# A change to a kernel

A Trainium2 kernel in raw Bass. Each change is traced through the code before it is run; then its result is given, and at the end why.

## The inputs

From the reference program:

~~~python
kernel_name = 'mk_flamingo_gated_d2_seqx_r4_b286a4'
~~~

The reference program's inputs, by name, type and shape:

~~~text
x: float32 [4, 1024, 256]
ctx_1024: float32 [4, 77, 256]
mask_BxS_ff1: float32 [4, 1024]
mask_BxS2_ik0: int32 [4, 77]
g_xattn: float32 [2]
g_ffn: float32 [2]
L0_xattn_Ws: float32 [256, 256]
L0_xattn_W: float32 [256, 256]
L0_xattn_w: float32 [256, 1]
L0_xattn_b: float32 [1, 256]
L0_xattn_Wcw: float32 [1, 256]
L0_xattn_bcw: float32 [1]
L0_xattn_Wcb: float32 [1, 256]
L0_xattn_bcb: float32 [1]
L0_ffn_W: float32 [256, 256]
L0_ffn_b: float32 [256]
L0_ffn_lora_down: float32 [4, 100]
L0_ffn_lora_up: float32 [50, 4]
L0_ffn_down_aux: float32 [100, 256]
L0_ffn_up_aux: float32 [256, 50]
L1_xattn_Wq: float32 [256, 256]
L1_xattn_bq: float32 [256]
L1_xattn_Wk: float32 [256, 256]
L1_xattn_bk: float32 [256]
L1_xattn_Wv: float32 [256, 256]
L1_xattn_bv: float32 [256]
L1_xattn_Wo: float32 [256, 256]
L1_xattn_bo: float32 [256]
L1_ffn_router_w: float32 [16, 256]
L1_ffn_bias: float32 [16]
L1_ffn_gate_w: float32 [16, 256, 256]
L1_ffn_up_w: float32 [16, 256, 256]
L1_ffn_down_w: float32 [16, 256, 256]
L1_ffn_sh_gate_w: float32 [256, 512]
L1_ffn_sh_up_w: float32 [256, 512]
L1_ffn_sh_down_w: float32 [512, 256]
~~~

## The kernel

This version passes the check below. Parts that the changes do not touch are left out, as marked.

~~~python
from contextlib import ExitStack
import numpy as np
import concourse.bass as bass
from concourse import mybir
F32 = mybir.dt.float32
F16 = mybir.dt.float16
I32 = mybir.dt.int32
ALU = mybir.AluOpType
ACT = mybir.ActivationFunctionType
AX = mybir.AxisListType.X
P = 128
D = 256
KC = D // P
B, S, TXT = 4, 1024, 77
TOK = 512
NT = TOK // P
STEPS = B * S // TOK
# ... lines 18 to 20 left out
PAIRS = HC * TXT
# ... lines 22 to 24 left out
GRP = -(-TXT // 4)
# ... lines 26 to 28 left out
NEG = -1e30
SCALE = 2.5
EPS = 1e-5
# ... lines 32 to 44 stand in the diff
        self.const, self.r, self.half = const, r, const % HALVES
    def at(self, per, k):
        return self.const * per + k if self.r is None else self.r * (2 * per) + (self.const * per + k)
    def batch_at(self, per, k):
        return self.batch() * per + k if self.r is None else self.r * per + (self.const // 2 * per + k)
    def batch(self):
        return self.const // 2 if self.r is None else self.r + self.const // 2
    def index(self):
        return self.const if self.r is None else self.r * 2 + self.const
class Chain:
    def __init__(self, eng, sem):
        self.eng, self.sem, self.n, self.per, self.at = eng, sem, 0, None, None
    def begin(self, at):
        self.at, self.n = at, 0
    def end(self):
        assert self.per in (None, self.n)
        self.per = self.n
    def link(self, ins):
        ins.then_inc(self.sem, 1)
        self.n += 1
        self.eng.wait_ge(self.sem, self.at(self.per or 0, self.n))
def build(nc, a, out):
    ctx = ExitStack()
    with ctx:
        ctx.enter_context(nc.allow_non_contiguous_dma(reason="small vectors and matrices, once"))
        def sb(name, shape, dt=F32):
            return ctx.enter_context(nc.sbuf_tensor(name, shape, dt))
        def sem(name):
            return ctx.enter_context(nc.semaphore(name))
# ... lines 74 to 76 left out
        down = sb("down", [P, 3, 2, KC, D], F16)
        W0h, W0l, W1h, W1l, Wqh, Wql, Wkh, Wkl, Wvh, Wvl, Woh, Wol = (
            sb(n, [P, KC, D], F16) for n in ("W0h", "W0l", "W1h", "W1l", "Wqh", "Wql",
                                             "Wkh", "Wkl", "Wvh", "Wvl", "Woh", "Wol"))
# ... lines 81 to 86 left out
        text_bias = sb("text_bias", [P, KC, B * TXT])
        scan_norm = sb("scan_norm", [P, 2, 2, NT])
        text_now = sb("text_now", [P, KC, TXT])
# ... lines 90 to 93 left out
        ctxT_hi, ctxT_lo = sb("ctxT_hi", [P, KC, B * TXT], F16), sb("ctxT_lo", [P, KC, B * TXT], F16)
        gains = sb("gains", [P, 4])
        bcol = sb("bcol", [P, KC])
# ... lines 97 to 106 left out
        xT_hi, xT_lo = sb("xT_hi", [P, KC, TOK], F16), sb("xT_lo", [P, KC, TOK], F16)
        eT_hi, eT_lo = sb("eT_hi", [P, 2, KC, TOK], F16), sb("eT_lo", [P, 2, KC, TOK], F16)
# ... lines 109 to 113 left out
        qT_hi, qT_lo = sb("qT_hi", [P, KC, TOK], F16), sb("qT_lo", [P, KC, TOK], F16)
# ... lines 115 to 121 left out
        hid_hi, hid_lo = sb("hid_hi", [P, 4, TOK], F16), sb("hid_lo", [P, 4, TOK], F16)
# ... lines 123 to 128 left out
        ctxT = work[:, 0:KC * B * TXT].rearrange("p (k t) -> p k t", k=KC)
# ... lines 130 to 149 left out
        rank_a = work[:, 0:512].bitcast(F16).rearrange("p (t e f) -> p t e f", t=NT, e=E)
        rank_b = work[:, 1024:1536].bitcast(F16).rearrange("p (t e f) -> p t e f", t=NT, e=E)
        rs = work[:, 2048:2048 + 11 * NT * E].rearrange("p (r t e) -> p r t e", r=11, t=NT)
# ... lines 153 to 160 stand in the diff
        psU = ctx.enter_context(nc.psum_tensor("psU", [P, 2, 512], F32))
        psY = ctx.enter_context(nc.psum_tensor("psY", [P, 2, D], F32))
        RHO = 2
        consts = sem("consts")
        x_loaded = sem("x_loaded")
        xscan_loaded = sem("xscan_loaded")
        stored = [sem("stored0"), sem("stored1")]
# ... lines 168 to 174 stand in the diff
            sem(n) for n in ("setup_pe", "setup_dve", "setup_act", "setup_chain", "pool_chain"))
        ctx8_ready, kv_ps, kv_hi, kv_lo, kv_chain = (
            sem(n) for n in ("ctx8_ready", "kv_ps", "kv_hi", "kv_lo", "kv_chain"))
        xn_scan, xT_scan, hi_scan, lo_scan = (sem(n) for n in ("xn_scan", "xT_scan", "hi_scan", "lo_scan"))
        feat_ready = sem("feat_ready")
# ... lines 180 to 185 left out
        h_ready = sem("h_ready")
        rho_part = sem("rho_part")
        rhoT_ready, rho_ps = sem("rhoT_ready"), sem("rho_ps")
        sm_sub, sm_exp = sem("sm_sub"), sem("sm_exp")
# ... lines 190 to 198 left out
        logit_ps, score_ready = sem("logit_ps"), sem("score_ready")
# ... lines 200 to 209 left out
        def expert(e, what):
            if e < E:
                return w256(a[f"L1_ffn_{what}_w"][e])
            s = e - E
            if what == "down":
# ... lines 215 to 231 stand in the diff
            if e >= 0:
                return ex, e
            return (Step(ex.const - 1, ex.r), e + EX) if ex.const else None
# ... lines 235 to 241 left out
        def kv_stage(i, sc, st):
            if st is None:
                return (sc, i - KV0) if sc and sc.const == 0 else (None, 0)
            return (st, i - KV) if st.half == 0 and st.const else (None, 0)
# ... lines 246 to 254 left out
        def _(sp):
            def load_x(st):
                if st.const:
                    sp.wait_ge(xn_ready, st.at(3, -2))
                sp.dma_start(xin[:, :, :], xv[st.index()]).then_inc(x_loaded, 16)
            def load_scan(st):
                if st.const:
                    sp.wait_ge(xn_scan, st.at(1, 0))
                sp.dma_start(xscan[:, :, :], xv[st.index()]).then_inc(xscan_loaded, 16)
            load_scan(Step(0))
            sp.dma_start(ctx_rows[0:TXT], a["ctx_1024"].rearrange("b t d -> t b d")).then_inc(text_loaded, 16)
            sp.dma_start(Ws, w256(a["L0_xattn_Ws"])).then_inc(text_loaded, 16)
            sp.dma_start(wcol[:, :], a["L0_xattn_w"].rearrange("(k p) o -> p (k o)", p=P)).then_inc(text_loaded, 16)
            sp.dma_start(bcol[:, :], a["L0_xattn_b"].rearrange("o (k p) -> p (k o)", p=P)).then_inc(text_loaded, 16)
            smalls = ["L0_xattn_W", "L0_ffn_W", "L1_xattn_Wk", "L1_xattn_Wv", "L1_xattn_Wq", "L1_xattn_Wo"]
            for n, name in enumerate(smalls):
                dst = small_stage[n].rearrange("p (k d) -> p k d", k=KC)
                sp.dma_start(dst, w256(a[name])).then_inc(small_loaded[n], 16)
            for n, name in enumerate(("Wcw", "Wcb")):
                sp.dma_start(wc_cols[:, n, :], a[f"L0_xattn_{name}"].rearrange("o (k p) -> p (o k)", p=P)).then_inc(wc_loaded, 16)
            for n, name in enumerate(("bcw", "bcb")):
                sp.dma_start(bc_row[:, n:n + 1], a[f"L0_xattn_{name}"].partition_broadcast(P)).then_inc(wc_loaded, 16)
            sp.dma_start(mask_int, a["mask_BxS2_ik0"].partition_broadcast(P)).then_inc(wc_loaded, 16)
            sp.dma_start(up_rows, a["L0_ffn_up_aux"].rearrange("(c p) u -> p c u", p=P)).then_inc(lora_loaded, 16)
            sp.dma_start(lora_dT[0:100], a["L0_ffn_lora_down"].rearrange("r d -> d r")).then_inc(lora_loaded, 16)
            sp.dma_start(lora_uT[0:4], a["L0_ffn_lora_up"].rearrange("u r -> r u")).then_inc(lora_loaded, 16)
            sp.dma_start(down_aux[0:100], a["L0_ffn_down_aux"]).then_inc(lora_loaded, 16)
            sp.dma_start(rw_rows[0:E], a["L1_ffn_router_w"].rearrange("e (k p) -> e k p", k=KC)).then_inc(lora_loaded, 16)
            for n, name in enumerate(("g_xattn", "g_ffn")):
                sp.dma_start(gains[:, 2 * n:2 * n + 2], a[name].partition_broadcast(P)).then_inc(rows_loaded, 16)
            for dst, name in ((bq, "L1_xattn_bq"), (bk, "L1_xattn_bk")):
                sp.dma_start(dst[:, :], a[name].rearrange("(k p) -> p k", p=P)).then_inc(rows_loaded, 16)
            for dst, name in ((b1_row, "L0_ffn_b"), (bo_row, "L1_xattn_bo"), (bv_row, "L1_xattn_bv"), (rbias, "L1_ffn_bias")):
# ... lines 288 to 318 stand in the diff
                    before = Step(ex.const - 1, ex.r)
                    sp.wait_ge(y_used, before.at(HID, HID))
# ... lines 321 to 336 stand in the diff
                sp.wait_ge(stored[h], 16 * B)
        @block.gpsimd
        def _(pool):
# ... lines 340 to 345 left out
            pool.wait_ge(text_loaded, 64)
            for k in range(KC):
                last = pool.tensor_tensor(wslide[:, k, 31:32], wslide[:, k, 31:32], wcol[:, k:k + 1], ALU.add)
            last.then_inc(consts, 1)
            cn.link(pool.memset(head_mask[:, :, :], 1.0))
            cn.link(pool.affine_select(out=head_mask[:, :, :], in_=head_mask[:, :, :], compare_op=ALU.is_ge, fill=0.0,
                                       base=0, pattern=[[-DH, HC], [0, TXT]], channel_multiplier=1))
            pool.affine_select(out=head_mask[:, :, :], in_=head_mask[:, :, :], compare_op=ALU.is_ge, fill=0.0,
                               base=DH - 1, pattern=[[DH, HC], [0, TXT]], channel_multiplier=-1).then_inc(consts, 1)
            cn.link(pool.memset(pair_mask[:, :, :, :], 1.0))
            cn.link(pool.affine_select(out=pair_mask[:, :, :, :], in_=pair_mask[:, :, :, :], compare_op=ALU.is_ge, fill=0.0,
                                       base=0, pattern=[[P, PCH], [-TXT, HC], [0, DH]], channel_multiplier=1))
            pool.affine_select(out=pair_mask[:, :, :, :], in_=pair_mask[:, :, :, :], compare_op=ALU.is_ge, fill=0.0,
                               base=TXT - 1, pattern=[[-P, PCH], [TXT, HC], [0, DH]], channel_multiplier=-1).then_inc(consts, 1)
            cn.link(pool.memset(head_sel[:, :, :, :], 0.0))
            pool.affine_select(out=head_sel[:, :, :, :], in_=head_sel[:, :, :, :], compare_op=ALU.not_equal, fill=1.0,
                               base=0, pattern=[[-HC, KC], [-1, HC], [0, TXT]], channel_multiplier=1).then_inc(consts, 1)
# ... lines 363 to 368 left out
            pool.memset(peakT[:, :], 0.0).then_inc(consts, 1)
            def slot(i, sc, st, ex):
# ... lines 371 to 377 stand in the diff
                if kst and 0 <= k0 < KVN:
                    for n in range(2 * k0, min(2 * (k0 + 1), 9)):
                        pool.wait_ge(kv_hi, kst.batch_at(9, n + 1))
                        lo, hi, src = kv_parts(n)
                        pool.tensor_tensor(lo, src, hi, ALU.subtract).then_inc(kv_lo, 1)
                if st is None:
                    return
                for m in range(2 * PCH):
                    if i == SCORE_SLOTS[m]:
# ... lines 387 to 393 stand in the diff
                for n, (lh, ll, rh, rl) in enumerate(terms):
                    pe.matmul(out_, lh, rh, start=n == 0, stop=False)
# ... lines 396 to 401 left out
            pe.wait_ge(text_loaded, 64)
            for b in range(B):
                for k in range(KC):
                    last = turn(psG[:, k, b * TXT:(b + 1) * TXT], ctx_rows[0:TXT, b, k * P:(k + 1) * P], TXT)
            last.then_inc(setup_pe, 1)
            pe.wait_ge(setup_dve, 1)
# ... lines 408 to 411 left out
            last.then_inc(setup_pe, 1)
            def setup_rest():
                pe.wait_ge(wc_loaded, 80)
                for n in range(2):
                    for k in range(KC):
                        last = pe.matmul(psG[:, n, 0:B * TXT], wc_cols[:, n, k:k + 1].to_broadcast([P, P]), ctxT[:, k, :],
                                         start=k == 0, stop=k == KC - 1)
                last.then_inc(setup_pe, 1)
                pe.wait_ge(lora_loaded, 80)
                for c in range(2):
                    pe.transpose(psY[0:50, 0, c * P:(c + 1) * P], up_rows[:, c, :], ident[:, :])
                for k in range(KC):
                    turn(psY[:, 1, 128 + k * E:128 + (k + 1) * E], rw_rows[0:E, k, :], E)
                pe.matmul(psF[0:4, 2, 0:D], lora_dT[0:100, :], down_aux[0:100, :], start=True, stop=True).then_inc(setup_pe, 1)
                pe.wait_ge(setup_dve, 4)
                pe.matmul(psF[0:50, 2, 0:D], lora_uT[0:4, 0:50], lora1[0:4, :], start=True, stop=True).then_inc(setup_pe, 1)
                pe.wait_ge(setup_dve, 5)
                pe.wait_ge(small_loaded[1], 16)
                wnat = small_stage[1].rearrange("p (o d) -> p o d", o=2)
                for k in range(KC):
                    pe.matmul(psU[:, k, 0:D], lora2[0:50, k * P:(k + 1) * P], up_auxT[0:50, :], start=True, stop=False)
                    for o in range(2):
                        last = pe.matmul(psU[:, k, o * P:(o + 1) * P], wnat[:, o, k * P:(k + 1) * P], ident[:, :],
                                         start=False, stop=o == 1)
                last.then_inc(setup_pe, 1)
            def gate_up(ex, q):
# ... lines 438 to 440 left out
                if ex.const == 0 and f == 0:
                    pe.wait_ge(split_done, 3 * e + 2)
# ... lines 443 to 448 left out
            def down_half(ex, e, hf):
# ... lines 450 to 454 left out
                for t in (2 * hf, 2 * hf + 1):
                    last = product(psY[:, t % 2], [(hid_hi[:, (2 * e + f) % 4, t * P:(t + 1) * P],
                                                    hid_lo[:, (2 * e + f) % 4, t * P:(t + 1) * P],
                                                    down[:, e % 3, 0, f], down[:, e % 3, 1, f]) for f in range(2)])
# ... lines 459 to 464 left out
            def rho_set(st, g, c):
                js = range(min(4, TXT - 4 * g))
                pe.wait_ge(h_ready, st.at(2 * TXT, 8 * g + (c + 1) * len(js)))
                for j in js:
                    n = 8 * g + c * len(js) + j
# ... lines 470 to 482 stand in the diff
                    for c in range(KC):
# ... lines 484 to 489 stand in the diff
                            if st.const == 0:
                                pe.wait_ge(consts, 2)
                            else:
# ... lines 493 to 499 stand in the diff
                    due = halves_at(ex, i)
                    if due:
# ... lines 502 to 504 left out
                if sc:
                    scan(i, sc)
                kst, k0 = kv_stage(i, sc, st)
# ... lines 508 to 514 stand in the diff
                        if n >= 2:
                            pe.wait_ge(kv_hi, kst.batch_at(9, n - 1))
                        if n < 4:
# ... lines 518 to 526 left out
                                                                      Wvh[:, k, :], Wvl[:, k, :]) for k in range(KC)])
                        last.then_inc(kv_ps, 1)
                if st is None:
# ... lines 530 to 547 stand in the diff
                    pe.wait_ge(lo_ready, st.at(8, 2))
                    for t in range(NT):
                        last = product(psF[:, t // 2, t % 2 * D:t % 2 * D + D],
                                       [(xT_hi[:, k, t * P:(t + 1) * P], xT_lo[:, k, t * P:(t + 1) * P],
# ... lines 552 to 554 left out
                if i == LN3T:
                    pe.wait_ge(xn_ready, st.at(3, 2))
                    transpose_x(xT_ps)
                if i == QPROJ:
                    pe.wait_ge(lo_ready, st.at(8, 4))
                    for c in range(KC):
                        product(psF[:, c], [(Wqh[:, k, c * P:(c + 1) * P], Wql[:, k, c * P:(c + 1) * P],
                                             xT_hi[:, k], xT_lo[:, k]) for k in range(KC)]).then_inc(q_ps, 1)
# ... lines 563 to 613 left out
                if i == WO:
                    pe.wait_ge(lo_ready, st.at(8, 6))
                    for t in range(NT):
                        last = product(psF[:, t // 2, t % 2 * D:t % 2 * D + D],
                                       [(xT_hi[:, k, t * P:(t + 1) * P], xT_lo[:, k, t * P:(t + 1) * P],
# ... lines 619 to 621 left out
                if i == LN4T:
                    pe.wait_ge(xn_ready, st.at(3, 3))
                    transpose_x(xT_ps)
                if i == ROUTE:
                    pe.wait_ge(lo_ready, st.at(8, 8))
                    for t in range(NT):
                        last = product(psF[:, 0, t * E:(t + 1) * E],
# ... lines 629 to 635 stand in the diff
        def _(act):
            def high_half(dst, ready, per, n, st, done):
# ... lines 638 to 649 stand in the diff
                        js = range(min(4, TXT - 4 * g))
                        if s >= 2:
                            act.wait_ge(rho_part, st.at(SETS, s - 1))
                        for j in js:
                            n = 8 * g + c * len(js) + j
                            act.activation(tanh_tiles[:, n % HRING], feat[:, c], ACT.Tanh,
                                           bias=text_now[:, c, 4 * g + j:4 * g + j + 1]).then_inc(h_ready, 1)
            def slot(i, sc, st, ex):
                if sc:
                    scan(i, sc)
                if ex:
                    if i % 3 > 0:
                        q = 2 * (i // 3) + i % 3 - 1
                        act.wait_ge(g_done, ex.at(HID, q + 1))
                        if q >= 4 or ex.const:
# ... lines 665 to 667 left out
                        act.copy(hid_hi[:, q % 4], tile3[:, q % 3]).then_inc(ghi_done, 1)
                    if i % 3 < 2:
                        q = 2 * (i // 3) + i % 3
                        act.wait_ge(gu_ps, ex.at(HID, q + 1))
                        if q >= 3 or ex.const:
                            act.wait_ge(glo_done, ex.at(HID, q - 2))
# ... lines 674 to 681 stand in the diff
                    act.wait_ge(sm_sub, st.at(1, 1))
                    act.activation(sm[:, 2], sm[:, 1], ACT.Exp).then_inc(sm_exp, 1)
                if i == FILM:
# ... lines 685 to 688 left out
                if i == LN2T:
                    high_half(xT_hi, xT_ps, 8, 0, st, hi_ready)
                if i == LN3T:
                    high_half(xT_hi, xT_ps, 8, 1, st, hi_ready)
                if i == QPROJ:
                    for c in range(KC):
                        act.wait_ge(q32_ready, st.at(2, c + 1))
                        act.copy(qT_hi[:, c], xn_t[:, c]).then_inc(q_hi, 1)
# ... lines 697 to 706 left out
                if i == OT:
                    high_half(xT_hi, xT_ps, 8, 2, st, hi_ready)
                if i == LN4T:
                    if st.const >= 2:
                        act.wait_ge(gu_ps, st.at(HID, -HID))
                    high_half(eT_hi[:, st.half], xT_ps, 8, 3, st, hi_ready)
                if i == ROUTE:
# ... lines 714 to 720 stand in the diff
            su.begin(lambda per, k: k)
            fr = Chain(dve, front_chain)
            sn = Chain(dve, scan_chain)
            kv = Chain(dve, kv_chain)
            def split(ch, hi, lo, src):
                ch.link(dve.tensor_copy(hi, src))
                return dve.tensor_tensor(lo, src, hi, ALU.subtract)
# ... lines 728 to 743 stand in the diff
                    d = dst.rearrange("p (j i) -> p i j", j=4)
                    op(d[:, 0:whole, :], src[:, 0:4 * whole].rearrange("p (i j) -> p i j", j=4))
                    su.link(op(d[:, whole, 0:TXT - 4 * whole], src[:, 4 * whole:TXT]))
                dve.wait_ge(setup_pe, 3)
                dve.wait_ge(wc_loaded, 80)
                for b in range(B):
                    for n, dst in enumerate((coef_w, coef_b)):
                        by_slot(dst[:, b], psG[:, n, b * TXT:(b + 1) * TXT], lambda d, s: dve.tensor_copy(d, s))
                    by_slot(text_mask[:, b], mask_int[:, b],
                            lambda d, s: dve.tensor_scalar(d, s, 1.0, -NEG, ALU.subtract, ALU.mult))
                dve.wait_ge(setup_pe, 4)
                dve.tensor_copy(up_auxT[0:50, :], psY[0:50, 0, :])
                split(su, RWh[:, :, :], RWl[:, :, :], psY[:, 1, 128:128 + KC * E].rearrange("p (k e) -> p k e", k=KC))
                dve.tensor_copy(lora1[0:4, :], psF[0:4, 2, 0:D]).then_inc(setup_dve, 1)
                dve.wait_ge(setup_pe, 5)
                dve.tensor_copy(lora2[0:50, :], psF[0:50, 2, 0:D]).then_inc(setup_dve, 1)
                for n, (hi, lo) in ((2, (Wkh, Wkl)), (3, (Wvh, Wvl)), (4, (Wqh, Wql)), (5, (Woh, Wol))):
                    dve.wait_ge(small_loaded[n], 16)
                    split(su, hi[:, :, :], lo[:, :, :], small_stage[n].rearrange("p (k d) -> p k d", k=KC))
                dve.wait_ge(setup_pe, 6)
                split(su, W1h[:, :, :], W1l[:, :, :], psU[:, :, 0:D]).then_inc(setup_dve, 1)
                dve.wait_ge(setup_act, 1)
                dve.wait_ge(rows_loaded, 128)
                dve.tensor_scalar(b1_row[:, :], b1_row[:, :], gains[:, 2:3], None, ALU.mult)
                dve.tensor_scalar(bo_row[:, :], bo_row[:, :], gains[:, 1:2], None, ALU.mult)
                dve.tensor_scalar(bq[:, :], bq[:, :], float(DH) ** -0.5, None, ALU.mult)
                su.link(dve.memset(combine[:, :, :, E:EX], 0.5))
                su.link(dve.tensor_scalar(combine[:, :, :, E:EX], combine[:, :, :, E:EX], gains[:, 3:4], None, ALU.mult))
# ... lines 772 to 785 stand in the diff
                for t in range(NT):
                    last = dve.bn_stats(stats[:, t, :], src[:, t, :])
                ch.link(last)
                dve.tensor_tensor(mean, stats[:, :, 1], stats[:, :, 4], ALU.add)
                dve.tensor_tensor(dif[:, :], stats[:, :, 1], stats[:, :, 4], ALU.subtract)
                ch.link(dve.tensor_tensor(veps[:, :], stats[:, :, 2], stats[:, :, 5], ALU.add))
                dve.tensor_scalar(mean, mean, 0.5, None, ALU.mult)
                dve.tensor_tensor(dif[:, :], dif[:, :], dif[:, :], ALU.mult)
                ch.link(dve.tensor_scalar(veps[:, :], veps[:, :], 1.0 / D, EPS, ALU.mult, ALU.add))
                ch.link(dve.scalar_tensor_tensor(out=veps[:, :], in0=dif[:, :], scalar=0.25, in1=veps[:, :],
                                                 op0=ALU.mult, op1=ALU.add))
            def inverse_root(ch, rstd):
                ch.link(dve.tensor_scalar(rstd.bitcast(I32), veps[:, :].bitcast(I32), -0.5, 1597463007.0,
                                          ALU.mult, ALU.add))
# ... lines 800 to 811 left out
            def low_half(hi, lo, ready, per, n, st, done):
                for c in range(KC):
                    dve.wait_ge(ready, st.at(per, 2 * n + c + 1))
                    dve.tensor_tensor(lo[:, c], psF[:, c], hi[:, c], ALU.subtract).then_inc(done, 1)
# ... lines 816 to 825 left out
            def route(part, st):
                score, biased = rs[:, 1], rs[:, 2]
                by = biased.rearrange("p t (g n) -> p t g n", g=NG)
                if part == 0:
                    dve.wait_ge(score_ready, st.at(1, 1))
# ... lines 831 to 860 left out
            def choose(st, score):
# ... lines 862 to 864 left out
                fr.link(dve.tensor_reduce(total, rs[:, 9], AX, ALU.add))
                fr.link(dve.tensor_scalar(total, total, 1e-20, None, ALU.add))
# ... lines 867 to 870 left out
            def add_y(ex, e, hf):
# ... lines 872 to 874 left out
                for t in (2 * hf, 2 * hf + 1):
                    xt = x[:, ex.half, t]
# ... lines 877 to 904 stand in the diff
                    due = halves_at(ex, i)
                    if due:
                        add_y(*due)
                    if k < 2:
                        q = 2 * e + k
                        dve.wait_ge(tanh_done, ex.at(HID, q + 1))
                        dve.scalar_tensor_tensor(out=tile3[:, q % 3], in0=tile3[:, q % 3], scalar=1.0, in1=psG[:, k],
                                                 op0=ALU.add, op1=ALU.mult).then_inc(v_done, 1)
                        dve.wait_ge(v_done, ex.at(HID, q + 1))
                        dve.tensor_tensor(tile3[:, q % 3], tile3[:, q % 3], psU[:, k], ALU.mult).then_inc(g_done, 1)
# ... lines 915 to 918 left out
                if sc:
                    scan(i, sc)
                kst, k0 = kv_stage(i, sc, st)
# ... lines 922 to 929 left out
                if kst and 0 <= k0 < KVN:
                    for n in range(2 * k0, min(2 * (k0 + 1), 9)):
                        lo, hi, tmp = kv_parts(n)
                        dve.wait_ge(kv_ps, kst.batch_at(9, n + 1))
                        if n >= 2:
                            dve.wait_ge(kv_lo, kst.batch_at(9, n - 1))
# ... lines 936 to 946 left out
                        dve.tensor_copy(hi, tmp).then_inc(kv_hi, 1)
# ... lines 948 to 953 left out
                if i == SOFT:
# ... lines 955 to 959 left out
                    dve.tensor_tensor(sm[:, 1], sm[:, 0], smax[:, :].unsqueeze(2).to_broadcast([P, NT, SL]),
                                      ALU.subtract).then_inc(sm_sub, 1)
# ... lines 962 to 1004 left out
                if i == QPROJ:
                    for c in range(KC):
                        dve.wait_ge(q_ps, st.at(2, c + 1))
                        dve.tensor_scalar(xn_t[:, c], psF[:, c], float(DH) ** -0.5, bq[:, c:c + 1], ALU.mult,
                                          ALU.add).then_inc(q32_ready, 1)
                    for c in range(KC):
                        dve.wait_ge(q_hi, st.at(2, c + 1))
                        dve.tensor_tensor(qT_lo[:, c], xn_t[:, c], qT_hi[:, c], ALU.subtract).then_inc(q_lo, 1)
# ... lines 1013 to 1035 left out
                if i == OT:
                    low_half(xT_hi, xT_lo, hi_ready, 8, 2, st, lo_ready)
                if i == WO:
                    for j in range(2):
                        dve.wait_ge(wo_ps, st.at(2, j + 1))
                        xj = xs[:, 2 * j:2 * j + 2].rearrange("p t d -> p (t d)")
                        last = dve.scalar_tensor_tensor(out=xj, in0=psF[:, j], scalar=gains[:, 1:2], in1=xj,
                                                        op0=ALU.mult, op1=ALU.add)
                    fr.link(last)
                if i == LN4T:
                    low_half(eT_hi[:, st.half], eT_lo[:, st.half], hi_ready, 8, 3, st, lo_ready)
                if ROUTE <= i < SLOTS:
# ... lines 1048 to 1054 stand in the diff
          "L0_xattn_Ws", "L0_xattn_W", "L0_xattn_w", "L0_xattn_b", "L0_xattn_Wcw", "L0_xattn_bcw",
          "L0_xattn_Wcb", "L0_xattn_bcb", "L0_ffn_W", "L0_ffn_b", "L0_ffn_lora_down", "L0_ffn_lora_up",
          "L0_ffn_down_aux", "L0_ffn_up_aux", "L1_xattn_Wq", "L1_xattn_bq", "L1_xattn_Wk", "L1_xattn_bk",
# ... lines 1058 to 1073 left out
~~~

## The check

Each version is built for the chip and then run in the instruction-level simulator with its race detector on. The run must end, and the outputs must be finite and agree with the reference within bounds. A version can fail by a data race, a semaphore race, a deadlock, NaN or inf, wrong values, a read of memory that it has not written, or a refusal by the build. The simulator fills memory that was never written with NaN and refuses most reads of bytes that still belong to an earlier tile.

## Change 1, to the kernel above

~~~diff
--- before.py
+++ after.py
@@ -32,13 +32,15 @@
 HRING = 8
 SETS = 2 * GRP
 SLOTS = 3 * EX
-LN1, LN1T, FEAT = 0, 3, 5
+NORM1, NORM1T, FEAT = 0, 3, 5
+PRELUDE = SLOTS - 1 - FEAT
 SOFT, FILM, KV, KVN, X1, LN2, LN2T, LIN, LN3, LN3T, QPROJ, PEAK, PEAKT, SCORES, PV, OT, WO, LN4, LN4T, ROUTE = (
     1, 4, 7, 5, 8, 9, 12, 14, 15, 18, 20, 22, 30, (31, 36), (35, 41), 42, 44, 45, 48, 50)
 PEAK_SLOTS = [PEAK + u for u in range(NT * KC)]
 SCORE_SLOTS = [first + k // 2 for first in SCORES for k in range(PCH)]
-BUSY = (SCORES[0], SCORES[0] + 1, SCORES[1], SCORES[1] + 1, OT, LN4T)
-TANH_SLOTS = [i for i in range(7, 53) if i not in BUSY]
+BUSY = (LN2T, LN3T, QPROJ, SCORES[0], SCORES[0] + 1, SCORES[0] + 2, SCORES[1], SCORES[1] + 1, OT, LN4T,
+        PRELUDE + NORM1T)
+TANH_SLOTS = [i for i in range(1, SLOTS - 2) if i not in BUSY]
 KV0 = 20
 class Step:
     def __init__(self, const, r=None):
@@ -153,8 +155,10 @@
         xn_t = xn[:, :, :].rearrange("p a b -> p (a b)").rearrange("p (c t) -> p c t", c=2)
         xn_o = xn[:, :, :].rearrange("p t (c h d) -> p c t h d", c=KC, h=HC)
         stage = [tile3[:, n, :] for n in range(3)]
-        stage2 = down[:, :, :, :, :].rearrange("p r a b c -> p r (a b c)")
-        small_stage = stage + [stage2[:, n, :].bitcast(F32) for n in range(3)]
+        stage += [down[:, n].rearrange("p a b c -> p (a b c)").bitcast(F32) for n in range(3)]
+        small_stage = [t[:, h].rearrange("p k t -> p (k t)").bitcast(F32) for t in (eT_hi, eT_lo) for h in range(2)]
+        small_stage += [t[:, :, :].rearrange("p k t -> p (k t)").bitcast(F32) for t in (qT_hi, qT_lo)]
+        RING = len(stage)
         down_tmp = [(hid_hi, hid_lo, n) for n in range(4)]
         psF = ctx.enter_context(nc.psum_tensor("psF", [P, 3, 512], F32))
         psG = ctx.enter_context(nc.psum_tensor("psG", [P, 2, 512], F32))
@@ -168,7 +172,7 @@
         text_loaded, wc_loaded, lora_loaded, rows_loaded = (
             sem(n) for n in ("text_loaded", "wc_loaded", "lora_loaded", "rows_loaded"))
         small_loaded = [sem(f"small_loaded{n}") for n in range(6)]
-        stage_loaded = [sem(f"stage_loaded{n}") for n in range(3)]
+        stage_loaded = [sem(f"stage_loaded{n}") for n in range(RING)]
         split_done = sem("split_done")
         down_stored = [sem(f"down_stored{n}") for n in range(4)]
         setup_pe, setup_dve, setup_act, setup_chain, pool_chain = (
@@ -215,17 +219,22 @@
                 return w256(a["L1_ffn_sh_down_w"][s * D:(s + 1) * D, :])
             return w256(a[f"L1_ffn_sh_{what}_w"][:, s * D:(s + 1) * D])
         staged = [(e, what) for e in range(EX) for what in ("gate", "up", "down")]
-        def run(eng, slot):
+        def run(eng, prelude, slot):
             def side_by_side(sc, mi, ex):
                 for i in range(SLOTS):
                     slot(i, sc, mi, ex)
+                    if prelude and sc and i >= PRELUDE and not (sc.const == STEPS - 1 and sc.r is None):
+                        prelude(i - PRELUDE, Step(sc.const + 1, sc.r))
+            if prelude:
+                for j in range(FEAT + 1):
+                    prelude(j, Step(0))
             side_by_side(Step(0), None, None)
             side_by_side(Step(1), Step(0), None)
             side_by_side(Step(2), Step(1), Step(0))
-            side_by_side(Step(3), Step(2), Step(1))
             with eng.Fori(0, STEPS // 2 - 2) as r:
+                side_by_side(Step(3, r), Step(2, r), Step(1, r))
                 side_by_side(Step(4, r), Step(3, r), Step(2, r))
-                side_by_side(Step(5, r), Step(4, r), Step(3, r))
+            side_by_side(Step(STEPS - 1), Step(STEPS - 2), Step(STEPS - 3))
             side_by_side(None, Step(STEPS - 1), Step(STEPS - 2))
             side_by_side(None, None, Step(STEPS - 1))
         def earlier(ex, e):
@@ -288,31 +297,29 @@
                 sp.dma_start(dst[:, :], a[name].partition_broadcast(P)).then_inc(rows_loaded, 16)
             load_scan(Step(1))
             load_x(Step(0))
-            sp.wait_ge(setup_dve, 6)
-            for n in range(len(staged) + 3):
-                if n >= 3:
-                    sp.wait_ge(split_done, n - 2)
-                    e, what = staged[n - 3]
+            for n in range(len(staged) + RING):
+                if n >= RING:
+                    sp.wait_ge(split_done, n - RING + 1)
+                    e, what = staged[n - RING]
                     if what == "down":
                         src = down_tmp[e % 4]
                         sp.dma_start(down_dram[e, :, 0:TOK], src[0][:, e % 4, :]).then_inc(down_stored[e % 4], 16)
                         sp.dma_start(down_dram[e, :, TOK:2 * TOK], src[1][:, e % 4, :]).then_inc(down_stored[e % 4], 16)
                 if n < len(staged):
                     e, what = staged[n]
-                    sp.dma_start(stage[n % 3].rearrange("p (k d) -> p k d", k=KC), expert(e, what)).then_inc(stage_loaded[n % 3], 16)
+                    sp.dma_start(stage[n % RING].rearrange("p (k d) -> p k d", k=KC), expert(e, what)).then_inc(stage_loaded[n % RING], 16)
             for n in range(4):
                 sp.wait_ge(down_stored[n], 32 * len(range(n, EX, 4)))
             def load_down(st, e):
                 if e < 3:
-                    if st.const > 0 or st.r is not None:
+                    if st.const:
                         sp.wait_ge(y_ps, st.at(HID, 2 * (e - 3) + 2))
                 else:
                     sp.wait_ge(y_ps, st.at(HID, 2 * (e - 3) + 2))
                 sp.dma_start(down[:, e % 3].rearrange("p a b c -> p (a b c)"), down_dram[e]).then_inc(down_loaded[e % 3], 16)
-            def rest(ex, scan=True):
-                if scan:
-                    sc = Step(ex.const + 2, ex.r)
-                    load_scan(sc)
+            def rest(ex, load_next_scan=True, load_middle=True):
+                if load_next_scan:
+                    load_scan(Step(ex.const + 3, ex.r))
                 for e in range(3):
                     load_down(ex, e)
                 if ex.const:
@@ -321,16 +328,17 @@
                     sp.dma_start(ov[before.index()], x[:, before.half]).then_inc(stored[before.half], 16)
                 for e in range(3, EX):
                     load_down(ex, e)
-                    if e == 6 and scan:
-                        load_x(sc)
+                    if e == 6 and load_middle:
+                        load_x(Step(ex.const + 2, ex.r))
+            load_scan(Step(2))
             load_x(Step(1))
             rest(Step(0))
-            rest(Step(1))
             with sp.Fori(0, STEPS // 2 - 2) as r:
+                rest(Step(1, r))
                 rest(Step(2, r))
-                rest(Step(3, r))
-            rest(Step(STEPS - 2), scan=False)
-            rest(Step(STEPS - 1), scan=False)
+            rest(Step(STEPS - 3), load_next_scan=False)
+            rest(Step(STEPS - 2), load_next_scan=False, load_middle=False)
+            rest(Step(STEPS - 1), load_next_scan=False, load_middle=False)
             sp.wait_ge(y_used, STEPS * HID)
             sp.dma_start(ov[STEPS - 1], x[:, 1]).then_inc(stored[1], 16)
             for h in range(2):
@@ -371,7 +379,7 @@
                 if ex and i % 3 > 0:
                     q = 2 * (i // 3) + i % 3 - 1
                     pool.wait_ge(ghi_done, ex.at(HID, q + 1))
-                    if q >= 4 or ex.const or ex.r is not None:
+                    if q >= 4 or ex.const:
                         pool.wait_ge(y_ps, ex.at(HID, 2 * (q // 2) - 2))
                     pool.tensor_tensor(hid_lo[:, q % 4], tile3[:, q % 3], hid_hi[:, q % 4], ALU.subtract).then_inc(glo_done, 1)
                 kst, k0 = kv_stage(i, sc, st)
@@ -387,7 +395,7 @@
                         k, rows = m % PCH, ROWS[m % PCH]
                         pool.wait_ge(p_hi_ready, st.at(2 * PCH, m + 1))
                         pool.tensor_tensor(p_lo[0:rows, k], p32[0:rows, m % 2], p_hi[0:rows, k], ALU.subtract).then_inc(p_lo_ready, 1)
-            run(pool, slot)
+            run(pool, None, slot)
         @block.tensor
         def _(pe):
             def product(out_, terms):
@@ -470,13 +478,15 @@
                     last = pe.matmul(psF[32 * j:32 * j + 32, RHO, :], wslide[:, c, 31 - g:63 - g], tanh_tiles[:, n % HRING],
                                      start=g == 0 and c == 0, stop=c == 1 and 4 * (g + 1) + j >= TXT)
                 last.then_inc(rho_part, 1)
-            def scan(i, st):
-                if i == LN1T:
+            def prelude(j, st):
+                if j == NORM1T:
                     pe.wait_ge(xn_scan, st.at(1, 1))
-                    if st.const:
-                        pe.wait_ge(sm_sub, st.at(1, 0))
+                    if st.const == 1:
+                        pe.wait_ge(kv_hi, 9)
+                    if st.const >= 2:
+                        pe.wait_ge(score_ready, st.at(1, -1))
                     transpose_x(xT_scan)
-                if i == FEAT:
+                if j == FEAT:
                     if st.const == 0:
                         pe.wait_ge(setup_dve, 3)
                     pe.wait_ge(lo_scan, st.at(2, 2))
@@ -484,6 +494,7 @@
                         last = product(psF[:, c], [(W0h[:, k, c * P:(c + 1) * P], W0l[:, k, c * P:(c + 1) * P],
                                                     xT_hi[:, k], xT_lo[:, k]) for k in range(KC)])
                     last.then_inc(feat_ps, 1)
+            def scan(i, st):
                 for s in range(SETS):
                     if i == TANH_SLOTS[s] + 1:
                         if s == 0:
@@ -493,7 +504,7 @@
                                 pe.wait_ge(rhoT_ready, st.at(1, 0))
                         rho_set(st, s // 2, s % 2)
             def slot(i, sc, st, ex):
-                if sc and sc.const == 0 and i == FEAT + 1:
+                if sc and sc.const == 0 and i == 0:
                     setup_rest()
                 if ex:
                     k = i % 3
@@ -508,7 +519,10 @@
                 if kst and 0 <= k0 < KVN:
                     if k0 == 0:
                         pe.wait_ge(ctx8_ready, kst.batch_at(1, 1))
-                        pe.wait_ge(feat_ready, kst.at(1, 2) if kst.const else 1)
+                        if kst.const:
+                            pe.wait_ge(sm_sub, kst.at(1, 1))
+                        else:
+                            pe.wait_ge(feat_ready, 2)
                     flat_hi = ctx8_hi.rearrange("p k h t -> p k (h t)")
                     flat_lo = ctx8_lo.rearrange("p k h t -> p k (h t)")
                     for n in range(2 * k0, min(2 * (k0 + 1), 9)):
@@ -530,18 +544,18 @@
                     return
                 if i == SOFT:
                     pe.wait_ge(rhoT_ready, st.at(1, 1))
-                    if st.const:
+                    if st.const < STEPS - 1:
+                        pe.wait_ge(feat_ready, st.at(2, 4))
+                    else:
                         pe.wait_ge(score_ready, st.at(1, 0))
-                    else:
-                        pe.wait_ge(kv_hi, 9)
                     for t in range(NT):
                         last = turn(psF[:, 0, t * P:(t + 1) * P], rhoT[:, t * P:(t + 1) * P])
                     last.then_inc(rho_ps, 1)
                 if i == LN2T:
                     if st.half == 0 and st.const:
                         pe.wait_ge(kv_hi, st.batch_at(9, 9))
-                    elif st.const < STEPS - 1:
-                        pe.wait_ge(feat_ready, st.at(1, 2))
+                    else:
+                        pe.wait_ge(sm_sub, st.at(1, 1))
                     pe.wait_ge(xn_ready, st.at(3, 1))
                     transpose_x(xT_ps)
                 if i == LIN:
@@ -629,7 +643,7 @@
                                        [(eT_hi[:, st.half, k, t * P:(t + 1) * P], eT_lo[:, st.half, k, t * P:(t + 1) * P],
                                          RWh[:, k, :], RWl[:, k, :]) for k in range(KC)])
                     last.then_inc(logit_ps, 1)
-            run(pe, slot)
+            run(pe, prelude, slot)
             for e, hf in last_halves:
                 down_half(Step(STEPS - 1), e, hf)
         @block.scalar
@@ -638,12 +652,15 @@
                 for c in range(KC):
                     act.wait_ge(ready, st.at(per, 2 * n + c + 1))
                     act.copy(dst[:, c], psF[:, c]).then_inc(done, 1)
+            def prelude(j, st):
+                if j == NORM1T:
+                    high_half(xT_hi, xT_scan, 2, 0, st, hi_scan)
             def scan(i, st):
                 for s in range(SETS):
                     if i == TANH_SLOTS[s]:
                         g, c = s // 2, s % 2
                         if s == 0:
-                            act.wait_ge(feat_ready, st.at(1, 1))
+                            act.wait_ge(feat_ready, st.at(2, 2))
                             if st.const == 0:
                                 act.wait_ge(rows_loaded, 128)
                                 act.activation(gains[:, :], gains[:, :], ACT.Tanh).then_inc(setup_act, 1)
@@ -674,8 +691,6 @@
                         else:
                             act.wait_ge(split_done, len(staged))
                         act.activation(tile3[:, q % 3], psG[:, q % 2], ACT.Tanh, scale=0.5).then_inc(tanh_done, 1)
-                if sc and i == LN1T:
-                    high_half(xT_hi, xT_scan, 2, 0, sc, hi_scan)
                 if st is None:
                     return
                 if i == SOFT + 1:
@@ -714,7 +729,7 @@
                     act.wait_ge(logit_ps, st.at(1, 1))
                     act.activation(rs[:, 0], psF[:, 0, 0:NT * E].rearrange("p (t e) -> p t e", t=NT), ACT.Tanh,
                                    scale=0.5).then_inc(score_ready, 1)
-            run(act, slot)
+            run(act, prelude, slot)
         @block.vector
         def _(dve):
             su = Chain(dve, setup_chain)
@@ -728,16 +743,17 @@
             su.link(dve.memset(coef_w[:, :, :], 0.0))
             su.link(dve.memset(coef_b[:, :, :], 0.0))
             su.link(dve.memset(text_mask[:, :, :], -3e38))
-            dve.wait_ge(setup_pe, 1)
-            su.link(dve.tensor_copy(ctxT, psG[:, :, 0:B * TXT]))
-            split(su, ctxT_hi[:, :, :], ctxT_lo[:, :, :], ctxT).then_inc(setup_dve, 1)
-            dve.wait_ge(setup_pe, 2)
-            dve.wait_ge(text_loaded, 64)
-            for c in range(KC):
-                last = dve.tensor_scalar(text_bias[:, c, :], psU[:, c, 0:B * TXT], bcol[:, c:c + 1], None, ALU.add)
-            last.then_inc(setup_dve, 1)
-            dve.wait_ge(small_loaded[0], 16)
-            split(su, W0h[:, :, :], W0l[:, :, :], small_stage[0].rearrange("p (k d) -> p k d", k=KC)).then_inc(setup_dve, 1)
+            def setup_text():
+                dve.wait_ge(setup_pe, 1)
+                su.link(dve.tensor_copy(ctxT, psG[:, :, 0:B * TXT]))
+                split(su, ctxT_hi[:, :, :], ctxT_lo[:, :, :], ctxT).then_inc(setup_dve, 1)
+                dve.wait_ge(setup_pe, 2)
+                dve.wait_ge(text_loaded, 64)
+                for c in range(KC):
+                    last = dve.tensor_scalar(text_bias[:, c, :], psU[:, c, 0:B * TXT], bcol[:, c:c + 1], None, ALU.add)
+                last.then_inc(setup_dve, 1)
+                dve.wait_ge(small_loaded[0], 16)
+                split(su, W0h[:, :, :], W0l[:, :, :], small_stage[0].rearrange("p (k d) -> p k d", k=KC)).then_inc(setup_dve, 1)
             def setup_rest():
                 def by_slot(dst, src, op):
                     whole = TXT // 4
@@ -772,14 +788,14 @@
                 dve.wait_ge(consts, 9)
             def split_expert(n):
                 e, what = staged[n]
-                dve.wait_ge(stage_loaded[n % 3], 16 * (n // 3 + 1))
+                dve.wait_ge(stage_loaded[n % RING], 16 * (n // RING + 1))
                 if what == "down":
                     if e >= 4:
                         dve.wait_ge(down_stored[e % 4], 32 * (e // 4))
-                    hi, lo, src = hid_hi[:, e % 4], hid_lo[:, e % 4], stage[n % 3]
+                    hi, lo, src = hid_hi[:, e % 4], hid_lo[:, e % 4], stage[n % RING]
                 else:
                     hi, lo = (gate_hi, gate_lo) if what == "gate" else (up_hi, up_lo)
-                    hi, lo, src = hi[:, e], lo[:, e], stage[n % 3].rearrange("p (k d) -> p k d", k=KC)
+                    hi, lo, src = hi[:, e], lo[:, e], stage[n % RING].rearrange("p (k d) -> p k d", k=KC)
                 split(su, hi, lo, src).then_inc(split_done, 1)
             def moments(ch, src, norm):
                 mean = norm[:, 0]
@@ -877,28 +893,30 @@
                     last = dve.scalar_tensor_tensor(out=xt, in0=psY[:, t % 2], scalar=combine[:, ex.half, t, e:e + 1],
                                                     in1=xt, op0=ALU.mult, op1=ALU.add)
                 last.then_inc(y_used, 1)
-            def scan(i, st):
-                if i == 0:
+            def prelude(j, st):
+                if j == NORM1:
                     sn.begin(st.at)
-                if i == LN1:
-                    sn.link(dve.tensor_copy(text_now[:, :, :], text_bias[:, :, bass.ds(st.batch() * TXT, TXT)]))
                     dve.wait_ge(xscan_loaded, st.at(16, 16))
                     moments(sn, xscan, scan_norm[:, st.half])
-                if i == LN1 + 1:
+                if j == NORM1 + 1:
                     normalise(sn, xscan, scan_norm[:, st.half], xn_scan)
-                if i == LN1T:
+                    if st.const == 0:
+                        setup_text()
+                if j == NORM1T:
                     low_half(xT_hi, xT_lo, hi_scan, 2, 0, st, lo_scan)
-                if i == FEAT:
+                if j == FEAT:
+                    if st.const:
+                        dve.wait_ge(h_ready, st.at(2 * TXT, 0))
                     dve.wait_ge(feat_ps, st.at(1, 1))
                     dve.tensor_copy(feat[:, :, :], psF[:, 0:KC]).then_inc(feat_ready, 1)
-                if st.const == 0 and i == FEAT + 1:
-                    setup_rest()
-                if st.const == 0 and i > FEAT + 1:
-                    n0 = FEAT + 2
-                    for n in range(len(staged) * (i - n0) // (SLOTS - n0), len(staged) * (i + 1 - n0) // (SLOTS - n0)):
+                    dve.tensor_copy(text_now[:, :, :], text_bias[:, :, bass.ds(st.batch() * TXT, TXT)]).then_inc(feat_ready, 1)
+                    sn.end()
+            def scan(i, st):
+                if st.const == 0:
+                    if i == 0:
+                        setup_rest()
+                    for n in range(len(staged) * i // (SLOTS - 3), min(len(staged) * (i + 1) // (SLOTS - 3), len(staged))):
                         split_expert(n)
-                if i == SLOTS - 1:
-                    sn.end()
             def slot(i, sc, st, ex):
                 if ex:
                     e, k = i // 3, i % 3
@@ -1048,7 +1066,7 @@
                     route(i - ROUTE, st)
                 if i == SLOTS - 1:
                     fr.end()
-            run(dve, slot)
+            run(dve, prelude, slot)
             for e, hf in last_halves:
                 add_y(Step(STEPS - 1), e, hf)
 INPUTS = ["x", "ctx_1024", "mask_BxS2_ik0", "g_xattn", "g_ffn",
~~~

### Trace

1. Hunks in diff order.
 - Constants: `PRELUDE` is added, and `BUSY` and `TANH_SLOTS` change.
 - Staging: `stage` grows to six (`tile3`, `down`); `small_stage` moves to `eT_hi`, `eT_lo`, `qT_hi`, `qT_lo`; `stage_loaded` becomes `RING` semaphores.
 - `run`: takes a prelude, and the loop bodies shift by one step.
 - SP: `setup_dve` wait removed, ring of six, scan loads one step earlier.
 - Pool: one condition shortened.
 - PE: prelude (banks 0 and 1 of `psF`), KV, SOFT and LN2T waits.
 - ACT: prelude; `feat_ready` now two per step.
 - DVE: `setup_text` nested, `text_now` moved, new split spread.

2. Slot counts. `ROUTE` is 50 and old tanh slots ran to 52, so 54 slots (EX 18) fit. `PRELUDE` = 53 - 5 = 48. `range(1, 52)` has 51 values; `BUSY` is 12, 18, 20, 31, 32, 33, 36, 37, 42, 48, 51, eleven values. That leaves 40 = `SETS` (2 x 20). The last tanh slot is 50, so PE's last rho set is in slot 51.

3. Step coverage, `STEPS` = 8. Bodies have scan 0, 1, 2; the loop gives 3, 4 (r=0) and 5, 6 (r=1); then 7. Preludes: 0 in front, 1, 2, 3 in bodies 0 to 2, then `Step(4, r)`, `Step(5, r)` give 4, 5, 6, 7; body 7 is excluded. `batch()` for `Step(3, r)` is r + 1, equal to (3 + 2r)//2. Each is run once.

4. Are the views right? `eT_hi[:, h]` is 2 x 512 F16 = 512 F32 = `KC * D`. `qT_hi` is the same, and `down[:, n]` is 2 x 2 x 256 F16 = 512 F32. All six small matrices have distinct bytes. First later writers are ACT and DVE at QPROJ of body 1 and at LN4T of bodies 1 and 2, downstream of DVE's `setup_rest`; PE's read of `small_stage[1]` precedes its own later transposes, whose `xT_ps` gates ACT.

5. Does removing `sp.wait_ge(setup_dve, 6)` expose the stages? It guarded smalls that shared stage bytes, and they no longer do. Ring trips: n=6 waits `split_done` 1, n=59 waits 54. `down` expert e=4 (index 14) waits for the store of e=0, issued at n=8 after three splits, so no cycle. `load_down` comes after all 54 splits, so overwriting `down` stages is ordered.

6. Split spread: 54*i//51 reaches 54 at i=50's upper bound; later ranges are empty because of `min`. All 54 are split once.

7. SP loads. `load_scan(Step(2))` waits `xn_scan` 2, met in body 0 slot 49; needed at body 1 slot 48. `rest(Step(0))` loads scan 3 and x 2; `rest(Step(2, 1))` loads scan 7 and x 6; `rest(Step(5))` loads x 7. Could `load_scan` hold back `load_down`? In `rest(Step(1, 0))` it waits `xn_scan` 4 (body 2, slot 49), while all downs of step 0 are already issued and those of step 1 are for body 3. DVE reaching slot 49 does not need them. No cycle.

8. Setup order. DVE runs NORM1 for step 0, normalises, then `setup_text`; PE ahead of `run` waits `setup_dve` 1, then prelude 3 needs `xn_scan`, and FEAT waits `setup_dve` 3. DVE gives 1, 2, 3 before `low_half`. `setup_rest` follows in slot 0 on both, using bank 2; its `setup_dve` 5 wait proves bank 2 was read before rho set 0 in slot 2. ACT's `setup_act` in slot 1 needs only `feat_ready` 2 and `rows_loaded`, so DVE's late wait is met.

9. Does the prelude's PE transpose in slot 51 collide in `psF`? For step k >= 2 it waits `score_ready` k - 1, the routing of step k - 2 in the same body: `st.at(1, -1)`. ACT has then read bank 0; bank 1's LN4T readers ended before ROUTE through `lo_ready`. For k = 1 `kv_hi` 9 closes it. FEAT waits `lo_scan`, which follows ACT's copies. SOFT for st = k waits 2k + 4, both increments of step k + 1; the last step instead takes `score_ready` 7. KV and LN2T wait `sm_sub`, after the score arithmetic on bank 0; the exact lines of that arithmetic are left out.

10. Shared SBUF. `transpose_x` reads the normalised tile. DVE normalises in slot 49 after its own slot 48 `low_half`, which follows the LN4T transposes. `xT_hi` is overwritten by ACT after `xT_scan`; the WO matmuls reading it precede those transposes on PE, where the Trainium skill's tensor engine page says matmuls complete in program order. The buffer written by `normalise` stands in left-out lines.

11. `feat` and `text_now`: can ACT still be reading them? DVE waits `h_ready` at `st.at(2 * TXT, 0)`, all earlier tanh instructions. Readers wait `st.at(2, 2)`, so both writes are complete.

12. `tanh_tiles` at s = 0 and 1 have no `rho_part` wait. ACT's `feat_ready` descends from FEAT's `feat_ps` in slot 53, behind the last rho set in slot 51 on PE. The ring is free.

13. Chains and conditions. The `sn` chain begins and ends within the prelude with the same count each time; `text_now` left it but carries its own increment. `stats` and `veps` are used in slots 48 and 49, after LN4's 45 and 46. Loop ex steps are const 1 and 2, so `if ex.const` equals the old longer condition; loop st are 2 and 3, so `st.const >= 2` holds.

14. Engine cross-waits at slot 51: ACT's `high_half` needs PE's transpose, which needs DVE slot 49 and ACT slot 50; DVE's `low_half` needs ACT. DVE slot 53 needs PE FEAT, which needs DVE slot 51. Acyclic.

15. Weighing: no fault was found. The riskiest access is the early prelude transpose into `psF` banks 0 and 1, closed by `pe.wait_ge(score_ready, st.at(1, -1))`. Residual doubt lies in left-out lines: aliases in `work`, other uses of `feat_ready` or `LN1`. The forecast is a pass.

Verdict before the run: it passes the check (chance of passing: 82 in 100).

### Result

The version passed the check.

## Why change 1 passed

A near version deadlocked:

~~~text
DeadlockException: Deadlock detected!
simulate(): machine quiescent with 41 timeline(s) still parked — deadlock:
  core 0 I-107: parked on SemWait { wait: SyncWait { sync_type: semaphore, id: 121, ant_name: Some("split_done"), wait_mode: sem_ge_imm, wait_value: Some(7), wait_reg: None }, receive_overhead_ns: 0 }
  core 0 I-11613: parked on SemWait { wait: SyncWait { sync_type: semaphore, id: 148, ant_name: Some("rho_part"), wait_mode: sem_ge_imm, wait_value: Some(18), wait_reg: None }, receive_overhead_ns: 8 }
[cut]
~~~

From that version to this one (the hunks that bear on the fault; 4 others are left out):

~~~diff
--- before.py
+++ after.py
@@ -789,12 +789,12 @@
             def split_expert(n):
                 e, what = staged[n]
-                dve.wait_ge(stage_loaded[n % 3], 16 * (n // 3 + 1))
+                dve.wait_ge(stage_loaded[n % RING], 16 * (n // RING + 1))
                 if what == "down":
                     if e >= 4:
                         dve.wait_ge(down_stored[e % 4], 32 * (e // 4))
-                    hi, lo, src = hid_hi[:, e % 4], hid_lo[:, e % 4], stage[n % 3]
+                    hi, lo, src = hid_hi[:, e % 4], hid_lo[:, e % 4], stage[n % RING]
                 else:
                     hi, lo = (gate_hi, gate_lo) if what == "gate" else (up_hi, up_lo)
-                    hi, lo, src = hi[:, e], lo[:, e], stage[n % 3].rearrange("p (k d) -> p k d", k=KC)
+                    hi, lo, src = hi[:, e], lo[:, e], stage[n % RING].rearrange("p (k d) -> p k d", k=KC)
                 split(su, hi, lo, src).then_inc(split_done, 1)
             def moments(ch, src, norm):
~~~

The place that could most easily have broken is the hand-over between SP's loads and DVE's splits once the stages number six. SP loads with `stage[n % RING]` and `stage_loaded[n % RING]`, and waits `split_done, n - RING + 1`. In this version DVE uses the same ring: `dve.wait_ge(stage_loaded[n % RING], 16 * (n // RING + 1))`, with source `stage[n % RING]`. Split 6 waits for 32 on semaphore 0, which load 6 supplies after one split. The rule comes from the code: both sides of a ring need the same modulus and the same trip count.

The near version kept `stage_loaded[n % 3], 16 * (n // 3 + 1)`. Splits 0 to 2 pass. Splits 3 to 5 need 32 on semaphores 0 to 2, met by loads 6 to 8, which need `split_done` 1 to 3. Split 6 needs 48 on semaphore 0, so a third load of that stage, load 12. SP issues load 12 only at `split_done` 7, while six splits are done. I-107 is parked on exactly that 7.

I-11613, on `rho_part` 18, is likely ACT before set 19, behind PE, which likely waits in slot 20 for `ctx8_ready` from the stopped DVE. Splits 3 to 5 did run there, and by the printed lines read stages 0 to 2 after loads 6 to 8 had overwritten them, so other matrices' bytes; the run stopped before any output was compared.

On a chip. No chip run of this version is shown, and a pass in the simulator leaves that open.

The trace in hindsight. The forecast was right. Step 5 comes nearest to the deciding point: its values (n=6 waits 1, n=59 waits 54, the store of e=0 at n=8) recount correctly. It closes only SP's side and the store; DVE's `stage_loaded` wait, where the near version broke, is never quoted. Step 15 names another access as riskiest.

Step 9 is false where it says "KV and LN2T wait `sm_sub`": for the first batch KV waits `feat_ready` 2, and LN2T of steps 2, 4 and 6 waits `kv_hi`.

The 40 tanh slots, 54 splits and eight steps recount correctly. Steps 9, 10 and 13 rest partly on left-out lines, step 2's EX 18 on an inference. The pass settles, for the simulator, the doubts about `work` aliases and unseen uses of `feat_ready` and `LN1`.

To carry over. When a staging ring changes depth, run the loader's and the consumer's waits together past the first reuse, checking that slot index, semaphore index and expected count use the same depth on both sides. Here the mismatch stops only at split 6.
